# A change to a kernel

A Trainium2 kernel in raw Bass. Each change is traced through the code before it is run; then its result is given, and at the end why.

## The kernel

This version passes the check below. Parts that the changes do not touch are left out, as marked.

~~~python
import numpy as np
import concourse.bass as bass
from concourse import mybir
from contextlib import ExitStack
def vit_tower_kernel(nc, x_t, gamma_t, tok_pack, aug_pack, wide_pack, b2_rows, rpb_rev, out):
    fp32 = mybir.dt.float32
    bf16 = mybir.dt.bfloat16
    ALU = mybir.AluOpType
    ACT = mybir.ActivationFunctionType
    AX = mybir.AxisListType.X
    P = 128
    D, N_ALL = x_t.shape
    T = gamma_t.shape[0]
    B = N_ALL // T
    NT = T // P
    HALF = T // 2
    NH, RPB = rpb_rev.shape
    DH = D // NH
    G = B * NH
    PARTS = 3
    E = b2_rows.shape[0] // PARTS
# ... lines 22 to 24 left out
    VC = 32
    FW = 2 * P
    CH = 512
    NCH = N_ALL // CH
    KX = 96
# ... lines 30 to 35 stand in the diff
    f_scratch = nc.dram_tensor("bias_parts", [G, PARTS, FW], bf16).ap()
    out_v = out.rearrange("(n p) d -> p n d", p=P)
    ctx = ExitStack()
    with ctx:
        def sb(name, shape, dt):
            return ctx.enter_context(nc.sbuf_tensor(name, shape, dt))
        def sem(name):
            return ctx.enter_context(nc.semaphore(name))
        gamma_sb = sb("gamma_sb", [P, NT, T], fp32)
        x_all = sb("x_all", [KX, N_ALL], fp32)
        tok_w = sb("tok_w", [D, tok_pack.shape[1]], fp32)
# ... lines 47 to 64 stand in the diff
        b2_rest = sb("b2_rest", [PARTS * E, D], fp32)
        b2_p = sb("b2_p", [P, PARTS, D], bf16)
        rpb_s = sb("rpb_s", [NH, RPB], fp32)
        f_diff = sb("f_diff", [NH, FW], fp32)
        f_rest = sb("f_rest", [NH, FW], fp32)
        f_p = sb("f_p", [NH, PARTS, FW], bf16)
        ident = sb("ident", [P, P], fp32)
        ident_b = sb("ident_b", [P, P], bf16)
# ... lines 73 to 75 left out
        rank = sb("rank", [P, B * NT, E], fp32)
# ... lines 77 to 89 left out
        h_all = sb("h_all", [P, B * NT, D], fp32)
        xc = sb("xc", [P, 2, NT, D], fp32)
        sq = sb("sq", [P, NT, D], fp32)
        hn = sb("hn", [P, 2, NT, D], fp32)
# ... lines 94 to 98 left out
        rstd = sb("rstd", [P, 2, NT], fp32)
        shrink = sb("shrink", [P, 2, 4, NT], fp32)
        vv_t = sb("vv_t", [P, HALF], fp32)
        hn_t = sb("hn_t", [D + 1, T], fp32)
# ... lines 103 to 111 left out
        probs = sb("probs", [P, 4, T], fp32)
        nmax = sb("nmax", [P, 2, NT], fp32)
        max_rest = sb("max_rest", [P, 2, NT], fp32)
        max_p = sb("max_p", [P, 2, PARTS, NT], bf16)
        max_t = sb("max_t", [PARTS * NT, P], bf16)
# ... lines 117 to 123 stand in the diff
        hot1 = sb("hot1", [P, B * NT, E], fp32)
        hot2 = sb("hot2", [P, B * NT, E], fp32)
        top1 = sb("top1", [P, B * NT], fp32)
        top2 = sb("top2", [P, B * NT], fp32)
        rk = sb("rk", [P, B * NT], fp32)
        gap = sb("gap", [P, B * NT], fp32)
        e_gap = sb("e_gap", [P, B * NT], fp32)
        den = sb("den", [P, B * NT], fp32)
        w_top1 = sb("w_top1", [P, B * NT], fp32)
        w_top2 = sb("w_top2", [P, B * NT], fp32)
        w_full = sb("w_full", [P, B * NT, E], fp32)
        w_rest = sb("w_rest", [P, B * NT, E], fp32)
        w_p = sb("w_p", [P, B * NT, PARTS, E], bf16)
        xn_all = gamma_sb[0:D + 1, 0:N_ALL // T, :].rearrange("p b t -> p (b t)")
        wt_all = gamma_sb[:, NT // 2:NT // 2 + N_ALL // (2 * T), :].rearrange("p b t -> p (b t)").bitcast(bf16)
# ... lines 139 to 142 left out
        ps = ctx.enter_context(nc.psum_tensor("ps", [P, 8, 512], fp32))
        tok_w_loaded = sem("tok_w_loaded")
        wide_loaded = sem("wide_loaded")
        small_loaded = sem("small_loaded")
        aug_loaded = sem("aug_loaded")
# ... lines 148 to 176 left out
        xc_ready = sem("xc_ready")
        sq_ready = sem("sq_ready")
# ... lines 179 to 181 left out
        hn_ready = sem("hn_ready")
# ... lines 183 to 193 left out
        qk_stored = [sem(f"qk_stored{i}") for i in range(PARTS)]
# ... lines 195 to 199 left out
        s1_reduced = [sem(f"s1_reduced{i}") for i in range(2)]
# ... lines 201 to 205 left out
        exp_done = [sem(f"exp_done{i}") for i in range(2)]
        pv_done = [sem(f"pv_done{i}") for i in range(4)]
        o_copied = [sem(f"o_copied{u}") for u in range(RING)]
        o_turned = sem("o_turned")
        o_normed = sem("o_normed")
# ... lines 211 to 220 stand in the diff
        w_turned = sem("w_turned")
        w_t_copied = sem("w_t_copied")
        up_done = sem("up_done")
# ... lines 224 to 231 left out
        res_seq = sem("res_seq")
# ... lines 233 to 244 left out
        def _(sp):
            sp.dma_start(tok_w[:, :], tok_pack).then_inc(tok_w_loaded, 16)
            sp.dma_start(x_all[0:D, 0:T], x_t[:, 0:T]).then_inc(x_loaded[0], 16)
            gamma_v = gamma_t.rearrange("(s p) t -> p s t", p=P)
            sp.dma_start(gamma_sb[:, 0:2, :], gamma_v[:, 0:2, :]).then_inc(gamma_loaded[0], 16)
            sp.dma_start(wide_w[:, :], wide_pack).then_inc(wide_loaded, 16)
# ... lines 251 to 265 left out
            def load_head(g, u):
                rows = PARTS * DH
# ... lines 268 to 329 left out
        def _(pool):
# ... lines 331 to 336 left out
            def ones_where(m, base, pattern, mult):
                return gp.affine_select(out=m, in_=m, compare_op=ALU.not_equal, fill=1.0, base=base,
                                        pattern=pattern, channel_multiplier=mult)
            after(gp.memset(ident[:, :], 0.0))
            ones_where(ident[:, :], 0, [[-1, P]], 1).then_inc(ident_ready, 1)
            for m, value in ((f_diff[:, :], 0.0), (b2_p[:, :, :], 0.0), (q_ring[D:P, :, :], 0.0),
                             (k_ring[D:P, :, :], 0.0), (k_ring[MAXROW:MAXROW + PARTS, :, :], 1.0)):
# ... lines 344 to 350 stand in the diff
            for m in (ident_b[:, :], pair_sum[:, :], pick[:, :, :]):
                after(gp.memset(m, 0.0))
            after(ones_where(ident_b[:, :], 0, [[-1, P]], 1))
# ... lines 354 to 360 left out
            def power(n):
                par = n % 2
                pool.wait_ge(var_ready, n + 1)
                gp.tensor_tensor(varm[:, par, :], var[:, par, :], inv_d[:, :], ALU.mult).then_inc(vare_ready, 1)
                pool.wait_ge(vare_ready, n * 2 + 1)
                gp.tensor_tensor(vare[:, par, :], varm[:, par, :], eps_s[:, :], ALU.add).then_inc(vare_ready, 1)
                pool.wait_ge(vare_ready, n * 2 + 2)
# ... lines 368 to 374 stand in the diff
                    pool.wait_ge(s1_reduced[1], g * (NT // 2) + NT // 2)
                    pool.wait_ge(max_turned[v], g2 + 1)
                    k = g * 3
                    def step(n, ins):
                        ins.then_inc(max_seq, 1)
                        pool.wait_ge(max_seq, k + n)
                    p0, p1, p2 = (max_p[:, v, i, :] for i in range(PARTS))
                    step(1, gp.tensor_tensor(p0, nmax[:, v, :], zeros[:, :], ALU.add))
# ... lines 383 to 393 stand in the diff
                def then(ins):
                    step[0] += 1
# ... lines 396 to 403 left out
                gp.tensor_tensor(rstd[:, par, :], rstd[:, par, :], w[:, 3, :], ALU.mult).then_inc(rstd_ready, 1)
        @block.scalar
        def _(act):
            A = nc.scalar
            def square(n):
                act.wait_ge(xc_ready, n + 1)
                act.wait_ge(var_ready, n)
                A.activation(sq[:, :, :], xc[:, n % 2, :, :], ACT.Square).then_inc(sq_ready, 1)
            def flat(a, b, rows=P):
                return ps[0:rows, a:b, :].rearrange("p a n -> p (a n)")
            def leave_g(b):
# ... lines 415 to 417 left out
                A.activation(g_t[:, b % 2, :], flat(4, 6, KX), ACT.Copy).then_inc(g_copied, 1)
                act.wait_ge(vt_projected, b + 1)
                act.wait_ge(v_turned, b)
                A.activation(vt_s[:, :], ps[:, 6, :], ACT.Copy).then_inc(vt_copied, 1)
# ... lines 422 to 439 left out
            for b in range(B + 1):
                for u in range(2 * NT):
# ... lines 442 to 457 left out
                    if u == 12 and b > 0:
# ... lines 459 to 461 left out
                        A.activation(qk_h[:, :], flat(6, 8), ACT.Identity,
                                     scale=qk_scale[:, 0:1]).then_inc(qk_h_ready, 1)
# ... lines 464 to 479 left out
            def output_copy(g, u):
                act.wait_ge(pv_done[3], g * (NT // 4) + 1)
                act.wait_ge(o_turned, g - 1)
                A.activation(o_t[:, :], ps[:, PVB, 0:2 * P], ACT.Copy).then_inc(o_copied[(u - 1) % RING], 1)
            def attend_act(it, first, last):
                for u in range(RING):
                    g = it * RING + u
                    for s in range(NT):
                        for j in range(2):
# ... lines 489 to 491 left out
                            A.activation(probs[:, s % 4, HALF * j:HALF * (j + 1)], ps[:, S2A + j, :],
                                         ACT.Exp).then_inc(exp_done[j], 1)
# ... lines 494 to 497 left out
            attend_act(0, True, False)
            with act.Fori(1, G // RING - 1) as it:
# ... lines 500 to 525 stand in the diff
                act.wait_ge(ffn_done, n)
                A.activation(ye_t[:, :], ps[:, 6, :], ACT.Copy).then_inc(ye_copied, 1)
            def experts_act(c2, first):
                for i in range(2):
                    n = c2 * 2 + i
                    for e2 in range(E // 2):
                        act.wait_ge(up_done, n * (E // 2) + (e2 + 1))
                        if not (first and i == 0 and e2 < 2):
                            act.wait_ge(hid_scaled[(2 * e2 - 3) % 4], n * 2 + e2 // 2)
                        A.activation(hid[:, e2 % 2, :], flat(2 * (e2 % 2), 2 * (e2 % 2) + 2),
# ... lines 536 to 541 stand in the diff
            leave_ye(NCH - 1)
        @block.vector
        def _(dve):
# ... lines 545 to 547 left out
                def step(ins):
                    count[0] += 1
                    ins.then_inc(counter, 1)
                    dve.wait_ge(counter, base + count[0])
# ... lines 552 to 554 left out
            V.memset(x_all[D:KX, 0:T], 1.0).then_inc(x_ones, 1)
# ... lines 556 to 559 left out
            for b in range(1, B):
                V.memset(x_all[D:KX, T * b:T * (b + 1)], 1.0).then_inc(x_ones, 1)
            for e in range(E):
                V.memset(rank[:, :, e:e + 1], float(E - e))
            def small_tables():
# ... lines 565 to 569 left out
                step(V.tensor_tensor(f_rest[:, :], f_diff[:, :], f_p[:, 0, :], ALU.subtract))
                step(V.tensor_copy(f_p[:, 1, :], f_rest[:, :]))
                V.tensor_tensor(f_p[:, 2, :], f_rest[:, :], f_p[:, 1, :], ALU.subtract).then_inc(f_ready, 1)
                rows = slice(0, PARTS * E)
                step(V.tensor_copy(b2_p[rows, 0, :], b2_r[:, :]))
# ... lines 575 to 580 stand in the diff
                par = n % 2
                step = chain(norm_seq, 2 * n)
                step(V.tensor_reduce(mean[:, par, :], src, AX, ALU.add))
                step(V.tensor_scalar(nmean[:, par, :], mean[:, par, :], -1.0 / D, None, ALU.mult))
                V.tensor_tensor(xc[:, par, :, :], src, over_d(nmean[:, par, :]), ALU.add).then_inc(xc_ready, 1)
            def norm_var(n):
                dve.wait_ge(sq_ready, n + 1)
                V.tensor_reduce(var[:, n % 2, :], sq[:, :, :], AX, ALU.add).then_inc(var_ready, 1)
# ... lines 589 to 594 stand in the diff
                dve.wait_ge(s1_ready, g * NT + (s + 1))
                bank = S1A + 2 * (s % 2)
                V.tensor_reduce(nmax[:, par, s:s + 1], ps[:, bank:bank + 2, :].rearrange("p a n -> p (a n)"),
                                AX, ALU.max, negate=True).then_inc(s1_reduced[s % 2], 1)
            first = 0
            for b in range(B + 1):
                n = b - 1
                for u in range(2 * NT):
                    if b < B:
# ... lines 604 to 609 left out
                        V.tensor_tensor(gated[:, at % 4, :], ps[:, at % 3, :],
                                        gamma_sb[:, s, HALF * j:HALF * (j + 1)], ALU.mult).then_inc(tok_gated, 1)
# ... lines 612 to 619 left out
                    if u == 3:
                        dve.wait_ge(y_turned, b)
                        if n == 0:
                            dve.wait_ge(wide_loaded, 16)
                        bo_m = bo_b.rearrange("p (a b d) -> p a b d", a=1, b=1).to_broadcast([P, NT // 2, 2, D])
                        V.tensor_tensor(y_s[:, :, :].rearrange("p (j c) d -> p c j d", j=2),
                                        ps[:, 7, :].rearrange("p (c j d) -> p c j d", j=2, d=D), bo_m,
                                        ALU.add).then_inc(y_read, 1)
                        dve.wait_ge(y_read, b)
                        V.tensor_scalar(neg_s[:, :, :], y_s[:, :, :], 0.0, alpha, ALU.min, ALU.mult).then_inc(y_seq, 1)
                    if u == 4:
                        dve.wait_ge(y_seq, b)
                        V.scalar_tensor_tensor(out=h_n, in0=y_s[:, :, :], scalar=0.0, in1=neg_s[:, :, :],
                                               op0=ALU.max, op1=ALU.add).then_inc(h_ready, 1)
# ... lines 634 to 639 left out
                    if u == 13:
                        dve.wait_ge(qk_h_ready, b)
                        dve.wait_ge(qk_m_ready, n)
                        V.scalar_tensor_tensor(out=qk_rest[:, :], in0=ps[:, 6:8, :].rearrange("p a n -> p (a n)"),
                                               scalar=qk_scale[:, 0:1], in1=qk_h[:, :], op0=ALU.mult,
                                               op1=ALU.subtract).then_inc(qk_r_ready, 1)
                    if u == 14:
# ... lines 647 to 649 left out
                        V.tensor_tensor(qk_l[:, :], qk_rest[:, :], qk_m[:, :], ALU.subtract).then_inc(qk_l_ready, 1)
            def normalize(n):
                dve.wait_ge(o_turned, n + 1)
                o_v = ps[:, MISC, 0:2 * P].rearrange("p (c j x) -> p c j x", c=2, x=VC)
                rec_v = o_rec[:, :].rearrange("p (c j o) -> p c j o", c=2, o=1)
                V.reciprocal(rec_v, o_v[:, :, :, DH:DH + 1]).then_inc(rec_ready, 1)
                dve.wait_ge(rec_ready, n + 1)
# ... lines 657 to 662 stand in the diff
                    for s in range(NT):
                        if not (last and u >= RING - 2):
                            if s == 0:
                                dve.wait_ge(max_split, g + 1)
# ... lines 667 to 717 stand in the diff
                    dve.wait_ge(out_stored[i], stored)
                V.tensor_tensor(out_s[:, i, :, :], ps[:, 7, 0:CH // P * D].rearrange("p (m d) -> p m d", d=D),
                                h_all[:, ds(n * (CH // P), CH // P), :], ALU.add).then_inc(out_ready, 1)
            def experts_dve(c2, first):
                for i in range(2):
                    n = c2 * 2 + i
                    for e in range(E):
                        dve.wait_ge(hid_ready[(e // 2) % 2], n * 2 + (e // 4 + 1))
                        dve.wait_ge(spread_done, n * E + (e + 1))
                        if not (first and i == 0 and e < 4):
# ... lines 728 to 733 stand in the diff
            with dve.Fori(1, NCH // 2) as c2:
                experts_dve(c2, False)
            residual(NCH - 1, 1, 16 * (NCH // 2 - 1) + 1)
        @block.tensor
        def _(pe):
            mm = nc.tensor.matmul
            def turn_four(dst_bank, src, done):
                for c in range(NT // 2):
                    last = nc.tensor.transpose(ps[:, dst_bank, P * c:P * (c + 1)], src[:, P * c:P * (c + 1)],
                                               ident[:, :])
                last.then_inc(done, 1)
            def turn(src, bank, done):
                for m in range(NT):
                    c = m % (NT // 2)
                    last = nc.tensor.transpose(ps[0:D, bank + m // (NT // 2), P * c:P * (c + 1)], src(m), ident[:, :])
                last.then_inc(done, 1)
            pe.wait_ge(tok_w_loaded, 16)
            mm(ps[0:D + 1, 3, 0:D + 1], wq_t, wk_t, start=True, stop=True)
            mm(ps[0:D + 1, 3, P:P + D], wv_t, wo_s, start=True, stop=True).then_inc(folded, 1)
# ... lines 753 to 810 left out
            first = 0
# ... lines 812 to 869 left out
            def scores_by_key(g, s, u):
                for j in range(2):
                    pe.wait_ge(exp_done[j], g * NT + (s + 1))
# ... lines 873 to 880 left out
            def values(it, g, m, u):
                if m == 0 and not (isinstance(g, int) and g == 0):
                    pe.wait_ge(o_copied[(u - 1) % RING], it + (2 if u else 1))
                for j in range(2):
                    pe.wait_ge(exp_done[j], g * NT + (m + 2))
# ... lines 886 to 889 left out
            def turn_output(before, copied, maxima):
                pe.wait_ge(o_copied[before], copied)
                pe.wait_ge(max_copied, maxima)
# ... lines 893 to 898 stand in the diff
                    ahead = not (last and u >= RING - 2)
                    start, end = first and u == 0, last and u == RING - 1
# ... lines 901 to 905 left out
                    for s in range(NT):
# ... lines 907 to 915 left out
                        if s == 1 and not end:
                            if not (first and u < 2):
                                pe.wait_ge(o_normed, g - 1)
                            turn_maxima(g + 1, (u + 1) % 2)
                        if s == 4 and end:
# ... lines 921 to 926 stand in the diff
            attend_pe(G // RING - 1, False, True)
            for m in (NT - 2, NT - 1):
                values(G // RING - 1, G - 1, m, RING - 1)
# ... lines 930 to 964 stand in the diff
                   start=(e < 2), stop=(e >= E - 2)).then_inc(down_done[e % 4], 1)
            def finish(n, first):
                if not first:
# ... lines 968 to 975 left out
            def experts_pe(c2, first):
                for i in range(2):
                    n = c2 * 2 + i
                    start = first and i == 0
                    for e2 in range(E // 2):
                        if not (start and e2 < 2):
                            pe.wait_ge(hid_ready[e2 % 2], n * 2 + e2 // 2)
# ... lines 983 to 991 left out
                        for k in range(2):
                            if e2:
                                if e2 == 1 and k == 0 and not start:
                                    pe.wait_ge(ye_copied, n)
# ... lines 996 to 1002 stand in the diff
                experts_pe(c2, False)
            for k in range(2):
                down(NCH - 1, E - 2 + k)
            finish(NCH - 1, False)
def kernel(**inputs):
    import concourse.bacc as bacc
    from concourse.bass_utils import run_bass_kernel_spmd
    a = {k: np.asarray(v) for k, v in inputs.items()}
    x = a["x"]
    tok = lambda n: a["L0_tok_" + n]
    att = lambda n: a["L0_attn_" + n]
# ... lines 1014 to 1033 stand in the diff
    nc = bacc.Bacc("TRN2", target_bir_lowering=False, num_devices=1)
    feeds, args = {}, []
    for name, v in arrays.items():
        v = np.ascontiguousarray(v)
        feeds[name] = v
        args.append(nc.dram_tensor(name, v.shape, mybir.dt.from_np(v.dtype), kind="ExternalInput").ap())
# ... lines 1040 to 1043 left out
~~~

## The check

Each version is built for the chip and then run in the instruction-level simulator with its race detector on. The run must end, and the outputs must be finite and agree with the reference within bounds. A version can fail by a data race, a semaphore race, a deadlock, NaN or inf, wrong values, a read of memory that it has not written, or a refusal by the build. The simulator fills memory that was never written with NaN and refuses most reads of bytes that still belong to an earlier tile.

## Change 1, to the kernel above

~~~diff
--- before.py
+++ after.py
@@ -30,6 +30,7 @@
     EPS = 1e-5
     SCALE = float(DH) ** -0.5
     LOWEST = -3.0e38
+    RT = N_ALL // P // 2
     ds = bass.ds
     qk_scratch = nc.dram_tensor("qk_parts", [G, 2, PARTS, DH, T], bf16).ap()
     v_scratch = nc.dram_tensor("v_padded", [G, P, NT * VC], fp32).ap()
@@ -47,18 +48,19 @@
         A = D + 1
         wq_t, wk_t, wv_t = (tok_w[:, A * i:A * (i + 1)] for i in range(3))
         wo_s = tok_w[:, 3 * A:3 * A + D]
-        gam_c = tok_w[:, 3 * A + D:3 * A + D + 1]
-        bet_c = tok_w[:, 3 * A + D + 1:3 * A + D + 2]
         aug_w = sb("aug_w", [D + 1, aug_pack.shape[1]], fp32)
         qk_w = aug_w[:, 0:2 * D]
         vv_w = aug_w[:, 2 * D:3 * D]
-        proj_a = aug_w[:, 3 * D:4 * D]
-        wr_a = aug_w[:, 4 * D:4 * D + E]
-        w1_a = aug_w[:, 4 * D + E:].rearrange("p (e h) -> p e h", e=E)
+        wr_a = aug_w[:, 3 * D:3 * D + E]
+        w1_a = aug_w[:, 3 * D + E:].rearrange("p (e h) -> p e h", e=E)
         wide_w = sb("wide_w", [P, wide_pack.shape[1]], fp32)
         w2_s = wide_w[:, 0:E * D].rearrange("p (e d) -> p e d", e=E)
         bo_b = wide_w[:, E * D:E * D + D]
         alpha = wide_w[:, E * D + D:E * D + D + 1]
+        proj_s = wide_w[:, E * D + D + 1:E * D + 2 * D + 1]
+        proj_b, gam_c, bet_c = (wide_w[:, E * D + 2 * D + i:E * D + 2 * D + i + 1] for i in (1, 2, 3))
+        proj2 = sb("proj2", [P, P], fp32)
+        wr_pad = sb("wr_pad", [D + 1, VC], fp32)
         wqk = sb("wqk", [KX, KX], fp32)
         wvo = sb("wvo", [KX, D], fp32)
         b2_r = sb("b2_r", [PARTS * E, D], fp32)
@@ -117,7 +119,9 @@
         o_t = sb("o_t", [P, 2 * P], fp32)
         o_rec = sb("o_rec", [P, NT], fp32)
         attn = sb("attn", [P, NT, G * DH], fp32)
-        ao_t = sb("ao_t", [D + 1, 2, T], fp32)
+        ao_t = sb("ao_t", [P, HALF], fp32)
+        pt_s = sb("pt_s", [P, HALF], fp32)
+        lg_t = sb("lg_t", [P, HALF], fp32)
         lg = sb("lg", [P, B * NT, E], fp32)
         lg2 = sb("lg2", [P, B * NT, E], fp32)
         eq = sb("eq", [P, B * NT, E], fp32)
@@ -211,10 +215,16 @@
         wt_cleared = sem("wt_cleared")
         ao_turned = sem("ao_turned")
         ao_t_copied = sem("ao_t_copied")
+        weights_padded = sem("weights_padded")
         proj_done = sem("proj_done")
+        pt_copied = sem("pt_copied")
+        pt_turned = sem("pt_turned")
         xn_turned = sem("xn_turned")
         xn_ready = sem("xn_ready")
         routed = sem("routed")
+        lg_t_copied = sem("lg_t_copied")
+        lg_turned = sem("lg_turned")
+        lg_read = sem("lg_read")
         gap_ready = sem("gap_ready")
         e_gap_ready = sem("e_gap_ready")
         w_split = sem("w_split")
@@ -344,7 +354,7 @@
                 after(gp.memset(m, value))
             after(gp.memset(v_pad[:, :, :, :], 0.0))
             after(gp.memset(v_pad[:, :, :, DH:DH + 1], 1.0))
-            for m, value in ((hn_t[D:D + 1, :], 1.0), (ao_t[D:D + 1, :, :], 1.0)):
+            for m, value in ((hn_t[D:D + 1, :], 1.0), (proj2[:, :], 0.0), (wr_pad[:, :], 0.0)):
                 after(gp.memset(m, value))
             gp.memset(flip_b[:, :], 0.0).then_inc(pads_ready, 1)
             pool.wait_ge(pads_ready, 1)
@@ -368,7 +378,7 @@
                 return gp.tensor_tensor(rstd[:, par, :], vare[:, par, :], half_pow[:, :], ALU.pow)
             for b in range(B):
                 power(b).then_inc(rstd_ready, 1)
-            with pool.Fori(0, G // 2) as g2:
+            def split_maxima(g2):
                 for v in range(2):
                     g = g2 * 2 + v
                     pool.wait_ge(s1_reduced[0], g * (NT // 2) + NT // 2)
@@ -383,11 +393,14 @@
                     step(2, gp.tensor_tensor(max_rest[:, v, :], nmax[:, v, :], p0, ALU.subtract))
                     step(3, gp.tensor_tensor(p1, max_rest[:, v, :], zeros[:, :], ALU.add))
                     gp.tensor_tensor(p2, max_rest[:, v, :], p1, ALU.subtract).then_inc(max_split, 1)
+            split_maxima(0)
             pool.wait_ge(h_ready, B)
             gp.memset(wt_all, 0.0).then_inc(wt_cleared, 1)
             pool.wait_ge(wt_cleared, 1)
             gp.memset(xn_all[D:D + 1, :], 1.0).then_inc(wt_cleared, 1)
             pool.wait_ge(wt_cleared, 2)
+            with pool.Fori(1, G // 2) as g2:
+                split_maxima(g2)
             for b in range(B):
                 n, par = B + b, (B + b) % 2
                 step = [5 * b]
@@ -500,26 +513,38 @@
                 attend_act(it, False, False)
             attend_act(G // RING - 1, False, True)
             output_copy(G, 0)
+            def logits_copy(h):
+                act.wait_ge(routed, 2 * h + 2)
+                act.wait_ge(lg_turned, h)
+                A.activation(lg_t[:, :], ps[:, 7 if h else 4, :], ACT.Copy).then_inc(lg_t_copied, 1)
+            def xn_copy(b):
+                act.wait_ge(xn_turned, b + 1)
+                for j in range(2):
+                    rows = slice(D * j, D * (j + 1))
+                    last = A.activation(xn_all[0:D, T * b + HALF * j:T * b + HALF * (j + 1)], ps[rows, 1, :],
+                                        ACT.Identity, scale=gam_c[0:D, :], bias=bet_c[0:D, :])
+                last.then_inc(xn_ready, 1)
+            def exp_gap(h):
+                act.wait_ge(gap_ready, h + 1)
+                A.activation(e_gap[:, RT * h:RT * (h + 1)], gap[:, RT * h:RT * (h + 1)], ACT.Exp
+                             ).then_inc(e_gap_ready, 1)
+            def weights_copy(b):
+                act.wait_ge(w_turned, b + 1)
+                A.activation(wt_all[0:PARTS * E, T * b:T * (b + 1)],
+                             ps[:, 4 + b if b < 2 else 7, :].bitcast(bf16)[0:PARTS * E, 0:T],
+                             ACT.Copy).then_inc(w_t_copied, 1)
             act.wait_ge(wt_cleared, 2)
-            for t in range(B + 1):
-                if t < B:
-                    act.wait_ge(ao_turned, t + 1)
-                    if t >= 2:
-                        act.wait_ge(proj_done, t - 1)
-                    A.activation(ao_t[0:D, t % 2, :], flat(2 * (t % 2), 2 * (t % 2) + 2, D),
-                                 ACT.Copy).then_inc(ao_t_copied, 1)
-                    square(B + t)
-                if t > 0:
-                    b = t - 1
-                    act.wait_ge(xn_turned, t)
-                    A.activation(xn_all[0:D, T * b:T * (b + 1)], flat(2 * (b % 2), 2 * (b % 2) + 2, D), ACT.Identity,
-                                 scale=gam_c, bias=bet_c).then_inc(xn_ready, 1)
-            act.wait_ge(gap_ready, 1)
-            A.activation(e_gap[:, :], gap[:, :], ACT.Exp).then_inc(e_gap_ready, 1)
-            for b in range(B):
-                act.wait_ge(w_turned, b + 1)
-                A.activation(wt_all[0:PARTS * E, T * b:T * (b + 1)], ps[:, b, :].bitcast(bf16)[0:PARTS * E, 0:T],
-                             ACT.Copy).then_inc(w_t_copied, 1)
+            logits_copy(0)
+            act.wait_ge(ao_turned, B)
+            A.activation(ao_t[:, :], ps[:, 0, :], ACT.Copy).then_inc(ao_t_copied, 1)
+            act.wait_ge(proj_done, B)
+            A.activation(pt_s[:, :], ps[:, 2, :], ACT.Identity, bias=proj_b).then_inc(pt_copied, 1)
+            xn_copy(B - 2)
+            square(2 * B - 1)
+            exp_gap(0)
+            xn_copy(B - 1)
+            for b in range(2):
+                weights_copy(b)
             def leave_ye(n):
                 for k in (2, 3):
                     act.wait_ge(down_done[k], n * 2 + 2)
@@ -536,6 +561,12 @@
                                      ACT.Gelu).then_inc(hid_ready[e2 % 2], 1)
                         if e2 == 0 and not (first and i == 0):
                             leave_ye(n - 1)
+                        if first and i == 0 and e2 == 0:
+                            logits_copy(1)
+                        if first and i == 0 and e2 == 2:
+                            exp_gap(1)
+                        if first and i == 1 and e2 < 2:
+                            weights_copy(2 + e2)
             experts_act(0, True)
             with act.Fori(1, NCH // 2) as c2:
                 experts_act(c2, False)
@@ -575,6 +606,11 @@
                 step(V.tensor_tensor(b2_rest[:, :], b2_r[:, :], b2_p[rows, 0, :], ALU.subtract))
                 step(V.tensor_copy(b2_p[rows, 1, :], b2_rest[:, :]))
                 V.tensor_tensor(b2_p[rows, 2, :], b2_rest[:, :], b2_p[rows, 1, :], ALU.subtract).then_inc(b2_ready, 1)
+                dve.wait_ge(wide_loaded, 16)
+                dve.wait_ge(aug_loaded, 16)
+                for j in range(2):
+                    V.tensor_copy(proj2[D * j:D * (j + 1), D * j:D * (j + 1)], proj_s[D * j:D * (j + 1), :])
+                V.tensor_copy(wr_pad[:, 0:E], wr_a).then_inc(weights_padded, 1)
             def over_d(m):
                 return m.rearrange("p (m o) -> p m o", o=1).to_broadcast([P, NT, D])
             def norm_center(src, n):
@@ -589,6 +625,13 @@
             def norm_scale(n):
                 dve.wait_ge(rstd_ready, n + 1)
                 dve.wait_ge(xc_ready, n + 1)
+                if n >= B:
+                    V.tensor_tensor(hn[:, n % 2, :, :].rearrange("p (c j) d -> p j c d", j=2),
+                                    xc[:, n % 2, :, :].rearrange("p (j c) d -> p j c d", j=2),
+                                    rstd[:, n % 2, :].rearrange("p (j c o) -> p j c o", j=2, o=1
+                                                                ).to_broadcast([P, 2, NT // 2, D]),
+                                    ALU.mult).then_inc(hn_ready, 1)
+                    return
                 V.tensor_tensor(hn[:, n % 2, :, :], xc[:, n % 2, :, :], over_d(rstd[:, n % 2, :]),
                                 ALU.mult).then_inc(hn_ready, 1)
             def row_max(g, s, par):
@@ -657,6 +700,39 @@
                 V.tensor_tensor(attn[:, :, ds(n * DH, DH)].rearrange("p (j c) d -> p c j d", c=2),
                                 o_v[:, :, :, 0:DH], rec_v.to_broadcast([P, 2, NT // 2, DH]),
                                 ALU.mult).then_inc(o_normed, 1)
+            def attention_copy(b):
+                dve.wait_ge(ao_turned, b + 1)
+                V.tensor_copy(ao_t[:, :], ps[:, 0, :]).then_inc(ao_t_copied, 1)
+            def projection_copy(b):
+                dve.wait_ge(proj_done, b + 1)
+                V.tensor_scalar(pt_s[:, :], ps[:, 2, :], proj_b, None, ALU.add).then_inc(pt_copied, 1)
+            def residual_center(b):
+                h_b = h_all[:, NT * b:NT * (b + 1), :]
+                dve.wait_ge(pt_turned, b + 1)
+                V.tensor_tensor(h_b.rearrange("p (j c) d -> p c j d", j=2), h_b.rearrange("p (j c) d -> p c j d", j=2),
+                                ps[:, 3, :].rearrange("p (c j d) -> p c j d", j=2, d=D),
+                                ALU.add).then_inc(res_seq, 1)
+                dve.wait_ge(res_seq, b + 1)
+                norm_center(h_b, B + b)
+            def square_var(b):
+                par = (B + b) % 2
+                dve.wait_ge(xc_ready, B + b + 1)
+                V.tensor_tensor(sq[:, :, :], xc[:, par, :, :], xc[:, par, :, :], ALU.mult).then_inc(sq_ready, 1)
+                norm_var(B + b)
+            def scale_xn(b):
+                norm_scale(B + b)
+                dve.wait_ge(wt_cleared, 2)
+                dve.wait_ge(xn_turned, b + 1)
+                for j in range(2):
+                    rows = slice(D * j, D * (j + 1))
+                    last = V.tensor_scalar(xn_all[0:D, T * b + HALF * j:T * b + HALF * (j + 1)], ps[rows, 1, :],
+                                           gam_c[0:D, :], bet_c[0:D, :], ALU.mult, ALU.add)
+                last.then_inc(xn_ready, 1)
+            WITHIN = {(2, 0): [(attention_copy, 0)], (2, 1): [(projection_copy, 0)], (2, 2): [(residual_center, 0)],
+                      (2, 3): [(square_var, 0), (attention_copy, 1)], (2, 5): [(projection_copy, 1)],
+                      (2, 6): [(residual_center, 1)], (2, 7): [(square_var, 1)],
+                      (3, 0): [(scale_xn, 0)], (3, 1): [(attention_copy, 2)], (3, 2): [(projection_copy, 2)],
+                      (3, 3): [(residual_center, 2)], (3, 4): [(square_var, 2)], (3, 6): [(scale_xn, 1)]}
             def attend_dve(it, first, last):
                 for u in range(RING):
                     g = it * RING + u
@@ -667,51 +743,58 @@
                             row_max(g + 2, s, u % 2)
                         if s == 5 and not (first and u == 0):
                             normalize(g - 1)
+                        for stage, b in WITHIN.get((u, s), []) if last else []:
+                            stage(b)
             attend_dve(0, True, False)
             with dve.Fori(1, G // RING - 1) as it:
                 attend_dve(it, False, False)
             attend_dve(G // RING - 1, False, True)
             normalize(G - 1)
-            for t in range(B + 1):
-                if t < B:
-                    h_b = h_all[:, NT * t:NT * (t + 1), :]
-                    dve.wait_ge(proj_done, t + 1)
-                    V.tensor_tensor(h_b, h_b, ps[:, 4 + t % 2, :].rearrange("p (m d) -> p m d", d=D),
-                                    ALU.add).then_inc(res_seq, 1)
-                    dve.wait_ge(res_seq, t + 1)
-                    norm_center(h_b, B + t)
-                    norm_var(B + t)
-                if t > 0:
-                    norm_scale(B + t - 1)
-            def over_e(m):
-                return m[:, :].rearrange("p (m o) -> p m o", o=1).to_broadcast([P, B * NT, E])
             step = chain(route_seq, 0)
-            dve.wait_ge(routed, B)
-            step(V.tensor_copy(lg[:, :, :], ps[:, 6, 0:B * NT * E].rearrange("p (m e) -> p m e", e=E)))
-            step(V.tensor_reduce(top1[:, :], lg[:, :, :], AX, ALU.max))
-            step(V.tensor_tensor(eq[:, :, :], lg[:, :, :], over_e(top1), ALU.is_equal))
-            step(V.tensor_tensor(eq[:, :, :], eq[:, :, :], rank[:, :, :], ALU.mult))
-            step(V.tensor_reduce(rk[:, :], eq[:, :, :], AX, ALU.max))
-            step(V.tensor_tensor(hot1[:, :, :], rank[:, :, :], over_e(rk), ALU.is_equal))
-            step(V.scalar_tensor_tensor(out=lg2[:, :, :], in0=hot1[:, :, :], scalar=LOWEST, in1=lg[:, :, :],
-                                        op0=ALU.mult, op1=ALU.add))
-            step(V.tensor_reduce(top2[:, :], lg2[:, :, :], AX, ALU.max))
-            V.tensor_tensor(gap[:, :], top2[:, :], top1[:, :], ALU.subtract).then_inc(gap_ready, 1)
-            step(V.tensor_tensor(eq[:, :, :], lg2[:, :, :], over_e(top2), ALU.is_equal))
-            step(V.tensor_tensor(eq[:, :, :], eq[:, :, :], rank[:, :, :], ALU.mult))
-            step(V.tensor_reduce(rk[:, :], eq[:, :, :], AX, ALU.max))
-            step(V.tensor_tensor(hot2[:, :, :], rank[:, :, :], over_e(rk), ALU.is_equal))
-            dve.wait_ge(e_gap_ready, 1)
-            step(V.tensor_scalar(den[:, :], e_gap[:, :], 1.0, None, ALU.add))
-            step(V.reciprocal(w_top1[:, :], den[:, :]))
-            step(V.tensor_tensor(w_top2[:, :], w_top1[:, :], e_gap[:, :], ALU.mult))
-            step(V.tensor_tensor(hot1[:, :, :], hot1[:, :, :], over_e(w_top1), ALU.mult))
-            step(V.tensor_tensor(hot2[:, :, :], hot2[:, :, :], over_e(w_top2), ALU.mult))
-            step(V.tensor_tensor(w_full[:, :, :], hot1[:, :, :], hot2[:, :, :], ALU.add))
-            step(V.tensor_copy(w_p[:, :, 0, :], w_full[:, :, :]))
-            step(V.tensor_tensor(w_rest[:, :, :], w_full[:, :, :], w_p[:, :, 0, :], ALU.subtract))
-            step(V.tensor_copy(w_p[:, :, 1, :], w_rest[:, :, :]))
-            V.tensor_tensor(w_p[:, :, 2, :], w_rest[:, :, :], w_p[:, :, 1, :], ALU.subtract).then_inc(w_split, 1)
+            def tiles(m, h):
+                return m[:, RT * h:RT * (h + 1)]
+            def tiles_e(m, h):
+                return m[:, RT * h:RT * (h + 1), :]
+            def over_e(m, h):
+                return tiles(m, h).rearrange("p (m o) -> p m o", o=1).to_broadcast([P, RT, E])
+            def first_of(logits, top, hot, h):
+                step(V.tensor_reduce(tiles(top, h), tiles_e(logits, h), AX, ALU.max))
+                step(V.tensor_tensor(tiles_e(eq, h), tiles_e(logits, h), over_e(top, h), ALU.is_equal))
+                step(V.tensor_tensor(tiles_e(eq, h), tiles_e(eq, h), tiles_e(rank, h), ALU.mult))
+                step(V.tensor_reduce(tiles(rk, h), tiles_e(eq, h), AX, ALU.max))
+                step(V.tensor_tensor(tiles_e(hot, h), tiles_e(rank, h), over_e(rk, h), ALU.is_equal))
+            def route_first(h):
+                dve.wait_ge(lg_turned, h + 1)
+                lg_v = ps[:, 7 if h else 5, :].rearrange("p (c t x) -> p c t x", t=4, x=VC)[:, :, :, 0:E]
+                step(V.tensor_copy(tiles_e(lg, h).rearrange("p (t c) e -> p c t e", t=4), lg_v))
+                first_of(lg, top1, hot1, h)
+            def route_second(h):
+                step(V.scalar_tensor_tensor(out=tiles_e(lg2, h), in0=tiles_e(hot1, h), scalar=LOWEST,
+                                            in1=tiles_e(lg, h), op0=ALU.mult, op1=ALU.add))
+                first_of(lg2, top2, hot2, h)
+                V.tensor_tensor(tiles(gap, h), tiles(top2, h), tiles(top1, h), ALU.subtract).then_inc(gap_ready, 1)
+            def route_weights(h):
+                dve.wait_ge(e_gap_ready, h + 1)
+                step(V.tensor_scalar(tiles(den, h), tiles(e_gap, h), 1.0, None, ALU.add))
+                step(V.reciprocal(tiles(w_top1, h), tiles(den, h)))
+                step(V.tensor_tensor(tiles(w_top2, h), tiles(w_top1, h), tiles(e_gap, h), ALU.mult))
+                step(V.tensor_tensor(tiles_e(hot1, h), tiles_e(hot1, h), over_e(w_top1, h), ALU.mult))
+                step(V.tensor_tensor(tiles_e(hot2, h), tiles_e(hot2, h), over_e(w_top2, h), ALU.mult))
+                step(V.tensor_tensor(tiles_e(w_full, h), tiles_e(hot1, h), tiles_e(hot2, h), ALU.add))
+            def route_parts(h):
+                p0, p1, p2 = (w_p[:, RT * h:RT * (h + 1), i, :] for i in range(PARTS))
+                step(V.tensor_copy(p0, tiles_e(w_full, h)))
+                step(V.tensor_tensor(tiles_e(w_rest, h), tiles_e(w_full, h), p0, ALU.subtract))
+                step(V.tensor_copy(p1, tiles_e(w_rest, h)))
+                V.tensor_tensor(p2, tiles_e(w_rest, h), p1, ALU.subtract).then_inc(w_split, 1)
+            route_first(0)
+            residual_center(B - 1)
+            norm_scale(2 * B - 2)
+            norm_var(2 * B - 1)
+            route_second(0)
+            route_weights(0)
+            norm_scale(2 * B - 1)
+            route_parts(0)
             def residual(n, i, stored):
                 dve.wait_ge(ffn_done, n + 1)
                 if stored is not None:
@@ -728,6 +811,8 @@
                             dve.wait_ge(down_done[e % 4], n * 2 + e // 4)
                         V.tensor_tensor(hid_w[:, e % 4, :], hid[:, (e // 2) % 2, CH * (e % 2):CH * (e % 2 + 1)],
                                         ps[:, 4 + e % 2, :], ALU.mult).then_inc(hid_scaled[e % 4], 1)
+                        if first and i == 0 and e in (1, 3, 5, 6):
+                            {1: route_first, 3: route_second, 5: route_weights, 6: route_parts}[e](1)
                         if e == 3 and not (first and i == 0):
                             residual(n - 1, 1 - i, None if first else c2 * 16 + (1 if i else -15))
             experts_dve(0, True)
@@ -893,6 +978,53 @@
                 for c in range(2):
                     last = nc.tensor.transpose(ps[:, MISC, P * c:P * (c + 1)], o_t[:, P * c:P * (c + 1)], ident[:, :])
                 last.then_inc(o_turned, 1)
+            def turn_attention(b):
+                if b == 0:
+                    for i in range(2):
+                        pe.wait_ge(s1_reduced[i], G * NT // 2)
+                for c in range(NT // 2):
+                    for j in range(2):
+                        last = mm(ps[D * j:D * (j + 1), 0, P * c:P * (c + 1)],
+                                  attn[:, NT // 2 * j + c, D * b:D * (b + 1)], ident[:, :], start=True, stop=True)
+                last.then_inc(ao_turned, 1)
+            def project_attention(b):
+                pe.wait_ge(ao_t_copied, b + 1)
+                mm(ps[:, 2, :], proj2[:, :], ao_t[:, :], start=True, stop=True).then_inc(proj_done, 1)
+            def turn_projection(b):
+                pe.wait_ge(pt_copied, b + 1)
+                pe.wait_ge(res_seq, b)
+                turn_four(3, pt_s, pt_turned)
+            def turn_norm(b):
+                pe.wait_ge(hn_ready, B + b + 1)
+                pe.wait_ge(xn_ready, b)
+                for c in range(NT // 2):
+                    last = nc.tensor.transpose(ps[:, 1, P * c:P * (c + 1)],
+                                               hn[:, b % 2, 2 * c:2 * c + 2, :].rearrange("p m d -> p (m d)"),
+                                               ident[:, :])
+                last.then_inc(xn_turned, 1)
+            def logits(b):
+                pe.wait_ge(xn_ready, b + 1)
+                for j in range(2):
+                    t = 2 * (b % 2) + j
+                    last = mm(ps[VC * t:VC * (t + 1), 7 if b >= 2 else 4, :], wr_pad[:, :],
+                              xn_all[:, T * b + HALF * j:T * b + HALF * (j + 1)], start=True, stop=True)
+                last.then_inc(routed, 1)
+            def turn_logits(h):
+                pe.wait_ge(lg_t_copied, h + 1)
+                turn_four(7 if h else 5, lg_t, lg_turned)
+            def turn_weights(b):
+                pe.wait_ge(w_split, b // 2 + 1)
+                if b == 3:
+                    pe.wait_ge(w_t_copied, 3)
+                for m in range(NT):
+                    last = nc.tensor.transpose(
+                        ps[:, 4 + b if b < 2 else 7, :].bitcast(bf16)[0:PARTS * E, P * m:P * (m + 1)],
+                        w_p[:, NT * b + m, :, :].rearrange("p a e -> p (a e)"), ident_b[:, :])
+                last.then_inc(w_turned, 1)
+            WITHIN = {(2, 0): [(turn_attention, 0)], (2, 1): [(project_attention, 0)], (2, 3): [(turn_projection, 0)],
+                      (2, 4): [(turn_attention, 1)], (2, 5): [(project_attention, 1)],
+                      (2, 7): [(turn_projection, 1)], (3, 1): [(turn_norm, 0)], (3, 2): [(turn_attention, 2)],
+                      (3, 3): [(project_attention, 2)], (3, 5): [(turn_projection, 2)], (3, 7): [(turn_norm, 1)]}
             def attend_pe(it, first, last):
                 for u in range(RING):
                     g = it * RING + u
@@ -921,6 +1053,8 @@
                             pe.wait_ge(o_normed, g - 1)
                         if s == 4 and not start:
                             turn_output((u - 1) % RING, it + (2 if u else 1), G if end else g + 2)
+                        for stage, b in WITHIN.get((u, s), []) if last else []:
+                            stage(b)
             attend_pe(0, True, False)
             with pe.Fori(1, G // RING - 1) as it:
                 attend_pe(it, False, False)
@@ -930,35 +1064,21 @@
             pe.wait_ge(o_normed, G - 1)
             turn_output(RING - 1, G // RING + 1, G)
             pe.wait_ge(b2_ready, 1)
+            for j in range(2):
+                pe.wait_ge(exp_done[j], G * NT + 1)
+            for b in range(2):
+                logits(b)
             pe.wait_ge(o_normed, G)
-            for t in range(B + 1):
-                if t < B:
-                    if t >= 2:
-                        pe.wait_ge(xn_ready, t - 1)
-                    turn(lambda m: attn[:, m, D * t:D * (t + 1)], 2 * (t % 2), ao_turned)
-                    pe.wait_ge(ao_t_copied, t + 1)
-                    if t >= 2:
-                        pe.wait_ge(res_seq, t - 1)
-                    for m in range(NT):
-                        last = mm(ps[:, 4 + t % 2, D * m:D * (m + 1)], ao_t[:, t % 2, P * m:P * (m + 1)], proj_a,
-                                  start=True, stop=True)
-                    last.then_inc(proj_done, 1)
-                if t > 0:
-                    b = t - 1
-                    pe.wait_ge(hn_ready, B + t)
-                    turn(lambda m: hn[:, (B + b) % 2, m, :], 2 * (b % 2), xn_turned)
-                    pe.wait_ge(xn_ready, t)
-                    for m in range(NT):
-                        last = mm(ps[:, 6, E * (NT * b + m):E * (NT * b + m + 1)],
-                                  xn_all[:, T * b + P * m:T * b + P * (m + 1)], wr_a, start=True, stop=True)
-                    last.then_inc(routed, 1)
-            pe.wait_ge(w_split, 1)
-            for b in range(B):
-                for m in range(NT):
-                    last = nc.tensor.transpose(ps[:, b, :].bitcast(bf16)[0:PARTS * E, P * m:P * (m + 1)],
-                                               w_p[:, NT * b + m, :, :].rearrange("p a e -> p (a e)"), ident_b[:, :])
-                last.then_inc(w_turned, 1)
-            pe.wait_ge(w_t_copied, B)
+            turn_attention(B - 1)
+            turn_logits(0)
+            project_attention(B - 1)
+            turn_norm(B - 2)
+            turn_projection(B - 1)
+            turn_norm(B - 1)
+            for b in range(2):
+                turn_weights(b)
+            pe.wait_ge(w_t_copied, 2)
+            pe.wait_ge(xn_ready, B)
             def down(n, e):
                 pe.wait_ge(hid_scaled[e % 4], n * 2 + (e // 4 + 1))
                 mm(ps[D * (e % 2):D * (e % 2 + 1), 6, :], w2_s[:, e, :], hid_w[:, e % 4, :],
@@ -996,7 +1116,16 @@
                                 down(n, 2 * e2 - 2 + k)
                             elif not start:
                                 down(n - 1, E - 2 + k)
+                        if start and e2 == 0:
+                            for b in range(2, B):
+                                logits(b)
+                        if start and e2 == 1:
+                            turn_logits(1)
+                        if first and i == 1 and e2 < 2:
+                            turn_weights(2 + e2)
                         if e2 == 1 and not start:
+                            if first:
+                                pe.wait_ge(w_t_copied, B)
                             finish(n - 1, first and i == 1)
             experts_pe(0, True)
             with pe.Fori(1, NCH // 2) as c2:
@@ -1014,20 +1143,22 @@
     ffn = lambda n: a["L0_ffn_" + n]
     def aug(w, bias):
         return np.concatenate([w, bias.reshape(1, -1)], axis=0)
+    def twice(w):
+        return np.concatenate([w.reshape(w.shape[0], -1)] * 2, axis=0)
     w1 = ffn("W1")
     w2 = ffn("W2")
     arrays = {
         "x_t": x.reshape(-1, x.shape[-1]).T,
         "gamma_t": tok("d_gamma_batched").T,
         "tok_pack": np.concatenate([aug(tok("Wq"), tok("bq")).T, aug(tok("Wk"), tok("bk")).T,
-                                    aug(tok("Wv"), tok("bv")).T, tok("Wo"), ffn("gamma").reshape(-1, 1),
-                                    ffn("beta").reshape(-1, 1)], axis=1),
-        "aug_pack": np.concatenate([aug(att("qkv_w"), att("qkv_b")), aug(att("proj_w"), att("proj_b")),
-                                    aug(ffn("Wr"), ffn("br")),
+                                    aug(tok("Wv"), tok("bv")).T, tok("Wo")], axis=1),
+        "aug_pack": np.concatenate([aug(att("qkv_w"), att("qkv_b")), aug(ffn("Wr"), ffn("br")),
                                     aug(w1.transpose(1, 0, 2).reshape(w1.shape[1], -1), ffn("b1"))], axis=1),
         "wide_pack": np.concatenate([w2.transpose(1, 0, 2).reshape(w2.shape[1], -1),
                                      np.broadcast_to(tok("bo"), (w2.shape[1], tok("bo").size)),
-                                     np.broadcast_to(tok("prelu_a").reshape(1, 1), (w2.shape[1], 1))], axis=1),
+                                     np.broadcast_to(tok("prelu_a").reshape(1, 1), (w2.shape[1], 1)),
+                                     twice(att("proj_w")), twice(att("proj_b")), twice(ffn("gamma")),
+                                     twice(ffn("beta"))], axis=1),
         "b2_rows": np.concatenate([ffn("b2")] * 3, axis=0),
         "rpb_rev": att("rpb_table").T[:, ::-1],
     }
~~~

### Trace

1. The diff, in order.
 - Constants: `RT`. Views: `gam_c`/`bet_c` move from `tok_w` to `wide_w`; `proj_s` and `proj_b` are new, and so are the buffers `proj2` and `wr_pad`.
 - Buffers: `ao_t` becomes [P, HALF]; `pt_s` and `lg_t` are new.
 - Semaphores: `weights_padded`, `pt_copied`, `pt_turned`, `lg_t_copied`, `lg_turned`, `lg_read`.
 - Pool: memsets of `proj2` and `wr_pad`; `split_maxima(0)` is peeled and the `wt_all`/`xn_all` clears go ahead of the remaining splits.
 - ACT: new tail copies (banks 0, 1, 2, 4, 5, 7) and second-half routing work inside `experts_act`.
 - DVE: padded weight copies, permuted `norm_scale` for n >= B, a `WITHIN` table in the last attention trip, routing in two halves.
 - PE: a matching `WITHIN` table, a new tail, logits and weight turns inside `experts_pe`.
 - Host: packs rearranged.

2. Sizes. `ps[D * j:D * (j + 1)]` with j up to 1 and `proj2` at [P, P] give D = 64. A bank of four 128-column turns is HALF = 512, so T = 1024 and NT = 8. `turn_weights(2 + e2)` for e2 < 2, together with "for b in range(2, B)", fits B = 4, and `w_t_copied, B` is met by four copies. RT = 16. RING is 4, since `WITHIN` uses u = 2 and 3 in the last trip.

3. Are the new operands written? The `wide_pack` tail is alpha, then 64 columns of `proj_w`, then `proj_b`, gamma and beta. The view offsets E*D+D+1 and E*D+2D+1..3 match. `wr_a` now starts at 3D, as packed. The diagonal blocks of `proj2` read rows 64j of the doubled weight, legal on VectorE. `weights_padded` has no waiter, but PE reads `proj2` only after `ao_t_copied`, a later increment on the same VectorE queue, which the Trainium skill's PSUM page (PSUM — Partial Sum Buffer) calls strict FIFO. Whether `small_tables` waits for the Pool memsets lies in left-out lines 565 to 569.

4. Layout. `turn_attention` puts tile 4j+c at rows 64j, columns 128c. After `turn_four(3, pt_s, ...)`, column 128c+64j+d is tile 4j+c, which agrees with the `(c j d)` view in `residual_center`. `hn` slot 2c+j holds tile 4j+c, so the xn copies land at T*b+512j+128c. This closes consistently.

5. Semaphores shared between engines: `ao_t_copied` is incremented by DVE for b = 0..2 and by ACT for b = 3. ACT waits `ao_turned` 4, and PE reaches that only after `project_attention(2)` saw 3. `pt_copied` has the same form through `proj_done` 4. For `xn_ready`, ACT's first increment needs `xn_turned` 3, whose turn waits `xn_ready` 2. Ordered.

6. Last attention trip, DVE against PE.
 - DVE (2,0), (2,1): copies need PE (2,0), (2,1).
 - DVE (2,2) `residual_center(0)` needs `pt_turned` 1 from PE (2,3), whose `pt_copied` 1 came at DVE (2,1).
 - DVE (2,3) needs `ao_turned` 2 from PE (2,4). DVE (2,5) needs `o_turned` 30 and `proj_done` 2 from PE (2,4), (2,5).
 - PE (2,7) wants `res_seq` 1 and `pt_copied` 2, both earlier on DVE. DVE (2,6) then proceeds.
 - DVE (3,0) `scale_xn(0)` increments `hn_ready` to 5, then waits `xn_turned` 1. PE (3,1) waits exactly `hn_ready` 5. Good.
 - DVE (3,1), (3,2), (3,3) are met by PE (3,2), (3,3), (3,5).
 - DVE (3,6) gives `hn_ready` 6 and waits `xn_turned` 2; PE (3,7) waits 6. Good.
 Bank 0 is first reused after both `s1_reduced` reach 128, the full count of row maxima.

7. Tail after the last trip. Can each new wait be met in the order the queues hold?
 DVE: `normalize(G - 1)`, `route_first(0)`, `residual_center(B - 1)`, `norm_scale(2 * B - 2)`, `norm_var(2 * B - 1)`, and so on.
 PE: `logits(0)`, `logits(1)`, wait `o_normed` 32, `turn_attention(3)`, `turn_logits(0)`, `project_attention(3)`, `turn_norm(B - 2)`, `turn_projection(B - 1)`, `turn_norm(B - 1)`.
 Up to the projection: `xn_ready` is 2, so both logits run and `routed` is 2. ACT copies `lg_t`, PE turns it, DVE finishes `route_first(0)`. ACT copies `ao_t` (count 4), `project_attention(3)` gives `proj_done` 4, and ACT writes `pt_s` (`pt_copied` 4).

8. Next PE instruction: `turn_norm(2)` begins with "pe.wait_ge(hn_ready, B + b + 1)", that is 4 + 2 + 1 = 7. Who has incremented? Each `norm_scale(n)` increments once: n = 0..3 in the first phase gives 4, `scale_xn(0)` 5, `scale_xn(1)` 6. The seventh is `norm_scale(2 * B - 2)` = `norm_scale(6)`.
 DVE stands before it, in `residual_center(3)`: "dve.wait_ge(pt_turned, b + 1)", a wait for 4. The only source of `pt_turned` is `turn_four(3, pt_s, pt_turned)` inside `turn_projection`. Calls 0, 1 and 2 were made in `WITHIN`, so the count is 3. The fourth is `turn_projection(B - 1)`, placed behind `turn_norm(B - 2)` on PE.

9. Could something break the circle? PE holds at `hn_ready` 7 and cannot issue the turn that raises `pt_turned` to 4. DVE holds at `pt_turned` 4 and cannot issue the scale that raises `hn_ready` to 7. The DVE `WITHIN` table has `square_var` for b = 2 at (3,4) but no `scale_xn` or `norm_scale` for b = 2. ACT cannot help: it has written `pt_s` and sits in `xn_copy(2)` waiting `xn_turned` 3, which PE would give. Pool raises `rstd_ready` only. The PE reorder in the Trainium skill's TensorE page pulls LDWEIGHTS ahead, never a matmul past a queue's wait. The circle stands.

10. An extra early count of `hn_ready` would be the only escape. The printed `norm_scale` is its only shown source, and PE (3,1) waiting for 5 before the b = 0 `hn` is read shows the count is meant to be exact.

11. Later places, briefly. The earlier `wt_all` clear still waits `h_ready` B. `turn_weights(3)` reuses bank 7 after `w_t_copied` 3. `lg_read` is unused. The left-out aliases in lines 139 to 142 could hide an overlap, but only as a possibility. The wait circle of step 8 is met on every schedule, after attention ends, so the forecast is a run that stops with PE, VectorE and ScalarE waiting.

Verdict before the run: it deadlocks (chance of passing: 3 in 100).

### Result

The version deadlocked.

~~~text
DeadlockException: Deadlock detected!
simulate(): machine quiescent with 19 timeline(s) still parked — deadlock:
  core 0 I-1506: parked on SemWait { wait: SyncWait { sync_type: semaphore, id: 200, ant_name: Some("xn_turned"), wait_mode: sem_ge_imm, wait_value: Some(3), wait_reg: None }, receive_overhead_ns: 8 }
  core 0 I-2425: parked on SemWait { wait: SyncWait { sync_type: semaphore, id: 199, ant_name: Some("pt_turned"), wait_mode: sem_ge_imm, wait_value: Some(4), wait_reg: None }, receive_overhead_ns: 7 }
  core 0 I-4871: parked on SemWait { wait: SyncWait { sync_type: semaphore, id: 144, ant_name: Some("hn_ready"), wait_mode: sem_ge_imm, wait_value: Some(7), wait_reg: None }, receive_overhead_ns: 12 }
  core 0 I-5322: parked on SemWait { wait: SyncWait { sync_type: semaphore, id: 225, ant_name: Some("out_ready"), wait_mode: sem_ge_reg, wait_value: None, wait_reg: Some("SP_tmp_368") }, receive_overhead_ns: 0 }
  core 0 I-612: parked on SemWait { wait: SyncWait { sync_type: semaphore, id: 141, ant_name: Some("var_ready"), wait_mode: sem_ge_imm, wait_value: Some(8), wait_reg: None }, receive_overhead_ns: 35 }
[cut]
~~~

## Trying a fix

Step 8 found the circle. VectorE is parked on `pt_turned` 4 and TensorE on `hn_ready` 7; ScalarE's `xn_turned` 3 and Pool's `var_ready` 8 follow from it. `turn_projection(B - 1)` must precede `turn_norm(B - 2)`. The printed message is cut after five waits.

~~~diff
--- before.py
+++ after.py
@@ -1073,6 +1073,6 @@
             turn_logits(0)
             project_attention(B - 1)
+            turn_projection(B - 1)
             turn_norm(B - 2)
-            turn_projection(B - 1)
             turn_norm(B - 1)
             for b in range(2):
~~~

The moved turn needs only `pt_copied` 4 and `res_seq` 3, both already reachable. It gives `pt_turned` 4, then `norm_scale(6)` gives `hn_ready` 7 and ScalarE's copy and square follow. No count or bank changes. The remaining risk is a fault the stop hid: the expert-phase waits or bank 7; the wait for the `proj2` memset likely lies in left-out lines. The visible waits close, so a pass is expected. Chance of passing: 85 in 100.

The patched version passed the check.

The run confirms that the tail ends and the outputs agree with the reference; the patched version was not run on a chip. The patch cures the fault, giving up only the place of `turn_norm(B - 2)` ahead of the projection turn. "must precede" is too strong: by the code, moving `norm_scale(2 * B - 2)` ahead of `residual_center(B - 1)` on VectorE also opens the circle. The forecast's `proj2` wait was a guess at left-out lines.

## Why change 1 failed

The deciding rule comes from the code: each queue blocks at its wait, and each missing increment lies behind the other's. Before the change both engines kept one order per trip: TensorE projected batch t and then turned the norm of t - 1, while VectorE added the residual of t and then called `norm_scale(B + t - 1)`. A chip would hang too, since the Trainium skill's page on debugging hangs names an unsatisfiable set of semaphore waits as a cause; not run there.

The trace in hindsight. The forecast was right, by the real cause. Step 8 decided it; step 9 tested for an escape.

One clause is false. Step 9 says "Pool raises `rstd_ready` only"; its `power` also increments `vare_ready`, and `split_maxima` increments `max_split`. None of these feeds the circle, so the finding stands.

The counts of 30, 32 and 128 in steps 6 and 7 rest on G = 32, whose NH is not printed. Step 8's four first-phase increments rest on left-out lines, as step 10 partly admits; the parked TensorE wait confirms that six or fewer had arrived. The patched version's pass settles, for the checker, the left-out Pool order of step 3 and the alias doubt of step 11.

To carry over. When a change interleaves stages of several batches by hand on two engines, write each engine's tail order side by side and check that no wait's only remaining increment stands behind a wait that needs the first engine's later work.
